# Residual mixture-of-experts feed-forwards around a gated recurrence and multi-head attention

A Trainium2 kernel in raw Bass, and a series of changes to it. Each change is traced through the code, then its result is given.

The kernel runs sixteen expert jobs, four stages over four chunks of 512 tokens. In each step the tensor engine multiplies gate, up and down weights kept as high and low halves, while the scalar, vector and Pool engines form, weight and split the hidden activations. Norms, routing, the recurrence and attention are cut into small pieces that every compute engine walks in one common slot order, three slots a step, between the expert matmuls. These pieces share the PSUM banks `pa`, `pb` and `pc`; `reader` records for each bank the semaphore count that `take` awaits before the next fill. All other ordering is by explicit semaphores, with `link` separating dependent instructions on one engine.

## The inputs

The reference program's inputs, by name, type and shape:

~~~text
L0_attn_x: float32 [8, 256, 128]
L0_attn_W_f: float32 [384, 128]
L0_attn_b_f: float32 [384]
L0_attn_W_down: float32 [128, 192]
L0_ffn_W_router: float32 [8, 128]
L0_ffn_W_gate: float32 [8, 512, 128]
L0_ffn_W_up: float32 [8, 512, 128]
L0_ffn_W_down: float32 [8, 128, 512]
L1_attn_Wq: float32 [128, 128]
L1_attn_bq: float32 [128]
L1_attn_Wk: float32 [128, 128]
L1_attn_bk: float32 [128]
L1_attn_Wv: float32 [128, 128]
L1_attn_bv: float32 [128]
L1_attn_Wo: float32 [128, 128]
L1_attn_bo: float32 [128]
L1_ffn_Wg: float32 [16, 128]
L1_ffn_W1: float32 [16, 128, 128]
L1_ffn_b1: float32 [16, 128]
L1_ffn_W2: float32 [16, 128, 128]
L1_ffn_b2: float32 [16, 128]
L1_ffn_W3: float32 [16, 128, 128]
L1_ffn_b3: float32 [16, 128]
~~~

## The kernel

This version passes the check below. Parts that the changes do not touch are left out, as marked.

~~~python
from contextlib import ExitStack
import numpy as np
import concourse.bass as bass
import concourse.mybir as mybir
P = 128
TOK = 2048
SEQ = 256
CH = 4
CT = TOK // CH
TI = CT // P
NB = CT // SEQ
D = 128
E0, F0, FB = 8, 512, 4
E1 = 16
GR = 4
H, HD = 16, 8
HG = 4
EH = 192
MROW = 28
SCALE = 1.0 / float(np.sqrt(np.float32(HD)))
EPS = 1e-5
S0N, S1N = E0 * FB, E1
LAG = 4
C_ID, C_IOTA, C_TRI, C_MLQ, C_MLK, C_POW, C_EPS = 0, 128, 144, 160, 161, 162, 166
C_MASK1, C_MASK2, C_END = 170, 298, 426
JOBS = [("F1", c) for c in range(CH)] + [("F2", c) for c in range(CH)] \
     + [("G1", c) for c in range(CH)] + [("G2", c) for c in range(CH)]
def job_of(stage, c):
    return JOBS.index((stage, c))
def first_step(j):
    return S0N * min(j, 8) + S1N * max(j - 8, 0)
def steps(j):
    return S0N if j < 8 else S1N
def norm_pieces(stage, c):
    return [(n, stage, c) for n in ("ln_stats", "ln_rstd", "ln_scale", "ln_transpose", "ln_hi", "ln_lo")]
def weigh_pieces(stage, c):
    names = ["route_logits"]
    names += ["f_top", "f_gap", "f_places", "f_gates"] if stage[0] == "F" else \
        ["g_exp", "g_sigmoid", "g_groups", "g_choose", "g_top", "g_places", "g_weights"]
    return [(n, stage, c) for n in names + ["route_transpose", "route_out"]]
def route_pieces(stage, c):
    return norm_pieces(stage, c) + weigh_pieces(stage, c)
def attention_pieces(c):
    units = NB * HG
    out = []
    for i in range(2 * HG):
        out += [("att_qk", c, i)] + ([("att_qk_hi", c, i - 1), ("att_qk_split", c, i - 1)] if i else [])
    out += [("att_v", c, 0), ("att_qk_hi", c, 2 * HG - 1), ("att_qk_split", c, 2 * HG - 1), ("att_v_out", c, 0)]
    out += [("att_keys", c, 0)]
    for p in range(3):
        out += [("att_max", c, 0, p), ("att_max_out", c, 0, p)]
    out += [("att_keys", c, 1), ("att_shift", c, 0), ("att_shift_out", c, 0)]
    tail = []
    for u in range(units):
        more = u + 1 < units
        body = [("att_exp", c, u, 0)]
        for p in range(3):
            body += [("att_max", c, u + 1, p)] * more + [("att_exp_out", c, u, p)]
            body += [("att_exp", c, u, p + 1)] * (p < 2) + [("att_max_out", c, u + 1, p)] * more
        body += [("att_keys", c, u + 2)] * (u + 2 < units)
        body += [("att_shift", c, u + 1), ("att_shift_out", c, u + 1)] * more
        if tail:
            mixed = []
            for k, piece in enumerate(body):
                mixed.append(piece)
                mixed += tail[k * len(tail) // len(body):(k + 1) * len(tail) // len(body)]
            body, tail = mixed, []
        out += body + [("att_pv", c, u), ("att_pv_out", c, u)]
        if (u + 1) % HG == 0:
            b = u // HG
            if b + 1 < NB:
                out += [("att_v", c, b + 1), ("att_v_out", c, b + 1)]
            for t in range(SEQ // P):
                tail += [(n, c, b, t) for n in ("att_gather", "att_norm", "att_turn", "att_turn_out", "att_out", "att_add")]
    return out + tail
def side_pieces(j):
    out = []
    if j < 3:
        out += route_pieces("F1", j + 1)
    if j == 0:
        return out
    stage, c = JOBS[j - 1]
    out += [("post_transpose", j - 1, 0), ("post_add", j - 1, 0)]
    if stage == "F1":
        out += norm_pieces("A", c)
        for k in range(2):
            out += [(n, c, k) for n in ("rec_project", "rec_gates", "rec_input", "rec_scan")]
        out += [("rec_down", c, 0), ("rec_add", c, 0)]
        out += route_pieces("F2", c)
    elif stage == "F2":
        out += route_pieces("G1", c)
    elif stage == "G1":
        out += norm_pieces("B", c) + attention_pieces(c) + route_pieces("G2", c)
    return out
NORMS = [("F1", 0)] + [(p[1], p[2]) for j in range(len(JOBS)) for p in side_pieces(j) if p[0] == "ln_stats"]
ROUTES = [x for x in NORMS if x[0] in ("F1", "F2", "G1", "G2")]
def build(nc, x_d, const_d, wf_d, wg_d, ws_d, wa_d, wfd_d, wo_d, bf_d, b13_d, b2_d, aug_d, bv_d, bo_d, out_d):
    f32, f32r, bf16, u32 = mybir.dt.float32, mybir.dt.float32r, mybir.dt.bfloat16, mybir.dt.uint32
    ALU, ACT, AX = mybir.AluOpType, mybir.ActivationFunctionType, mybir.AxisListType
    ctx = ExitStack()
    with ctx:
        def sb(name, shape, dt=f32):
            return ctx.enter_context(nc.sbuf_tensor(name, shape, dt))
        def ps(name):
            return ctx.enter_context(nc.psum_tensor(name, [P, 512], f32))
        def sem(name):
            return ctx.enter_context(nc.semaphore(name))
        x = sb("x", [P, CH * TI, D])
        w_hi = sb("w_hi", [P, E0, 3 * F0], f32r)
        w_lo = sb("w_lo", [P, E0, 3 * F0], f32r)
# ... lines 111 to 179 left out
        w_scr = nc.dram_tensor("w_scr", (len(JOBS), E1, CT), f32, kind="Internal").ap()
# ... lines 181 to 183 left out
        pa, pb, pc = ps("pa"), ps("pb"), ps("pc")
        consts_in, smalls_in, x_in = sem("consts_in"), sem("smalls_in"), [sem(f"x_in{i}") for i in range(CH)]
        staged = [sem(f"staged{i}") for i in range(2)]
        w_split = sem("w_split")
        ws_split = sem("ws_split")
        setup_dve = sem("setup_dve")
        dve_chain, pool_chain = sem("dve_chain"), sem("pool_chain")
        gate_mm, up_mm, down_mm = sem("gate_mm"), sem("up_mm"), sem("down_mm")
        silu_done, weighted, hid_done, hi_done, lo_done = (
            sem(n) for n in ("silu_done", "weighted", "hid_done", "hi_done", "lo_done"))
        wbc_in = [sem(f"wbc_in{i}") for i in range(4)]
        wTm_in, b2_mm = sem("wTm_in"), sem("b2_mm")
        y_out, y_turned, x_added = sem("y_out"), sem("y_turned"), sem("x_added")
        ln_mv, ln_rs, ln_nrm, ln_T, ln_hi, ln_lo = (
            sem(n) for n in ("ln_mv", "ln_rs", "ln_nrm", "ln_T", "ln_hi", "ln_lo"))
        lg_mm, lg_read, lg_act, act_exp, w_tm, wT_mm, wT_out, w_stored = (
            sem(n) for n in ("lg_mm", "lg_read", "lg_act", "act_exp", "w_tm", "wT_mm", "wT_out", "w_stored"))
        rec_mm, rec_sig, rec_h, rec_y, rec_x = (sem(n) for n in ("rec_mm", "rec_sig", "rec_h", "rec_y", "rec_x"))
        qk_mm, qk_rd, qk_res = sem("qk_mm"), sem("qk_rd"), sem("qk_res")
        v_mm, v_out = sem("v_mm"), sem("v_out")
        k_zero, k_apart = sem("k_zero"), sem("k_apart")
        s1_mm, s1_max, m_T, q_shift, s2_mm, s2_exp, pv_mm, pv_out = (
            sem(n) for n in ("s1_mm", "s1_max", "m_T", "q_shift", "s2_mm", "s2_exp", "pv_mm", "pv_out"))
        o_T, o_nrm, o_T2, o_T2out, att_y, att_x = (
            sem(n) for n in ("o_T", "o_nrm", "o_T2", "o_T2out", "att_y", "att_x"))
        stored = sem("stored")
        block = ctx.enter_context(nc.Block())
        smalls = [(wfd[:, :, :], wfd_d), (wo[:, :], wo_d), (bf[:, :], bf_d), (b13[:, :, :], b13_d), (b2[:, :], b2_d),
                  (bv[:, :], bv_d.to_broadcast([P, D])), (bo[:, :], bo_d)]
        def nth_norm(stage, c):
            return NORMS.index((stage, c)) + 1
        def nth_route(stage, c):
            return ROUTES.index((stage, c)) + 1
        def norm_target(stage, c):
            if stage in ("A", "B"):
                return a_hi[:, :], a_lo[:, :]
            return n_hi[:, c * CT:(c + 1) * CT], n_lo[:, c * CT:(c + 1) * CT]
        def x_ready(eng, stage, c):
            if stage == "F1":
                eng.wait_ge(x_in[c], 16)
            elif stage == "F2":
                eng.wait_ge(rec_x, c + 1)
            elif stage == "G2":
                eng.wait_ge(att_x, 4 * (c + 1))
            else:
                eng.wait_ge(x_added, {"A": 0, "G1": 4, "B": 8}[stage] + c + 1)
        def place(j):
            pieces = side_pieces(j)
            skip = 3 * (LAG + 1) if j else 0
            at = {}
            for k, piece in enumerate(pieces):
                at.setdefault(skip + k * (3 * steps(j) - skip) // len(pieces), []).append(piece)
            return at
        placed = [place(j) for j in range(len(JOBS))]
        def pieces_at(j, i, subs):
            return [piece for s in subs for piece in placed[j].get(3 * i + s, [])]
        @block.tensor
        def _(pe):
            def mm3(out, lh, ll, rh, rl, start=True, stop=True):
                nc.tensor.matmul(out, lh, rh, start=start, stop=False)
                nc.tensor.matmul(out, lh, rl, start=False, stop=False)
                return nc.tensor.matmul(out, ll, rh, start=False, stop=stop)
            reader = {"pa": None, "pb": None, "pc": None}
            def take(bank):
                if reader[bank] is not None:
                    pe.wait_ge(*reader[bank])
            def ln_transpose(stage, c):
                n = nth_norm(stage, c)
                pe.wait_ge(ln_nrm, n)
                take("pa")
                for t in range(TI):
                    last = nc.tensor.transpose(pa[:, t * P:(t + 1) * P], nrm[:, t, :], ident)
                last.then_inc(ln_T, 1)
                reader["pa"] = (ln_lo, n)
            def route_logits(stage, c):
                n = nth_norm(stage, c)
                e, off = (E0, 512) if stage[0] == "F" else (E1, 520)
                pe.wait_ge(ln_hi, n)
                pe.wait_ge(ln_lo, n)
                take("pb")
                for t in range(TI):
                    s = slice(c * CT + t * P, c * CT + (t + 1) * P)
                    last = mm3(pb[:, t * e:(t + 1) * e], n_hi[:, s], n_lo[:, s], ws_hi[:, off:off + e], ws_lo[:, off:off + e])
                last.then_inc(lg_mm, 1)
                reader["pb"] = (lg_read, nth_route(stage, c))
            def route_transpose(stage, c):
                n = nth_route(stage, c)
                e = E0 if stage[0] == "F" else E1
                pe.wait_ge(w_tm, n)
                take("pb")
                for t in range(TI):
                    last = nc.tensor.transpose(pb[0:e, t * P:(t + 1) * P], wtm[:, t, 0:e], ident)
                last.then_inc(wT_mm, 1)
                reader["pb"] = (wT_out, n)
            def post_transpose(j, _):
                pe.wait_ge(y_out, j + 1)
                take("pc")
                for t in range(TI):
                    last = nc.tensor.transpose(pc[:, t * P:(t + 1) * P], y_fm[:, t * P:(t + 1) * P], ident)
                last.then_inc(y_turned, 1)
                reader["pc"] = (x_added, j + 1)
            def rec_project(c, k):
                pe.wait_ge(ln_hi, nth_norm("A", c))
                pe.wait_ge(ln_lo, nth_norm("A", c))
                for i, (name, bank) in enumerate((("pa", pa), ("pb", pb))):
                    take(name)
                    o = (2 * k + i) * P
                    last = mm3(bank[:, :], ws_hi[:, o:o + P], ws_lo[:, o:o + P], a_hi[:, :], a_lo[:, :])
                    reader[name] = (rec_sig, 3 * (2 * c + k) + 2) if i == 0 else (rec_h, 2 * c + k + 1)
                last.then_inc(rec_mm, 1)
            def rec_down(c, _):
                pe.wait_ge(rec_h, 2 * (c + 1))
                take("pc")
                for t in range(TI):
                    s = slice(t * P, (t + 1) * P)
                    nc.tensor.matmul(pc[:, s], r_h[0][:, s], wfd[:, 0, :], start=True, stop=False)
                    last = nc.tensor.matmul(pc[:, s], r_h[1][0:EH - P, s], wfd[0:EH - P, 1, :], start=False, stop=True)
                last.then_inc(rec_y, 1)
                reader["pc"] = (rec_x, c + 1)
            def att_qk(c, i):
                if i == 0:
                    pe.wait_ge(ln_hi, nth_norm("B", c))
                    pe.wait_ge(ln_lo, nth_norm("B", c))
                    pe.wait_ge(w_split, E0 + 6)
                g, what = i // 2, i % 2
                name, bank = (("pa", pa), ("pb", pb))[what]
# ... lines 310 to 312 left out
                nc.tensor.matmul(bank[:, :], aug_hi[:, o:o + P], pos_r, start=False, stop=False)
                nc.tensor.matmul(bank[:, :], aug_lo[:, o:o + P], pos_r, start=False, stop=True).then_inc(qk_mm, 1)
                reader[name] = (qk_res, 8 * c + i + 1)
            def att_v(c, b):
                take("pc")
                for t in range(SEQ // P):
                    s = slice(b * SEQ + t * P, b * SEQ + (t + 1) * P)
                    last = mm3(pc[:, t * P:(t + 1) * P], a_hi[:, s], a_lo[:, s], wa_hi[:, 1024:1152], wa_lo[:, 1024:1152])
                last.then_inc(v_mm, 1)
                reader["pc"] = (v_out, 2 * c + b + 1)
            def att_max(c, u, p):
                b, g = divmod(u, HG)
                nth = 3 * (8 * c + u) + p
                name, bank = "pa", pa
                if p == 0:
                    pe.wait_ge(k_apart, 2 * (8 * c + u + 1))
                take(name)
                heads = range(4) if p == 0 else range(2 * p - 2, 2 * p)
                w = P if p == 0 else SEQ
                for i, h in enumerate(heads):
                    t0 = b * SEQ + (0 if p == 0 else P)
                    nc.tensor.matmul(bank[:, i * w:(i + 1) * w], q_r[:, g, t0:t0 + P],
                                     k_one[:, u % 2, h, 0:w], start=True, stop=False)
                    last = nc.tensor.matmul(bank[:, (i + 1) * w - P:(i + 1) * w], ident_b[:, :], mask1_b[:, :],
                                            start=False, stop=True)
                last.then_inc(s1_mm, 1)
                reader[name] = (s1_max, nth + 1)
            def att_shift(c, u):
                pe.wait_ge(s1_max, 3 * (8 * c + u + 1))
                take("pb")
                for t in range(SEQ // P):
                    last = nc.tensor.transpose(pb[:, t * P:(t + 1) * P], mpad[:, t, :], ident)
                last.then_inc(m_T, 1)
                reader["pb"] = (q_shift, 8 * c + u + 1)
            def att_exp(c, u, p):
                b, g = divmod(u, HG)
                nth = 3 * (8 * c + u) + p
                name, bank = "pb", pb
                if p == 0:
                    pe.wait_ge(q_shift, 8 * c + u + 1)
                take(name)
                heads = range(4) if p == 2 else range(2 * p, 2 * p + 2)
# ... lines 355 to 362 left out
                reader[name] = (s2_exp, nth + 1)
            def att_pv(c, u):
                b, g = divmod(u, HG)
                pe.wait_ge(s2_exp, 3 * (8 * c + u + 1))
                if g == 0:
                    pe.wait_ge(v_out, 2 * c + b + 1)
                take("pc")
                for h in range(4):
# ... lines 371 to 376 left out
                reader["pc"] = (pv_out, 8 * c + u + 1)
            def att_gather(c, b, t):
                k = 2 * (2 * c + b) + t
                pe.wait_ge(pv_out, 4 * (2 * c + b + 1))
                take("pc")
                for g in range(HG):
                    last = nc.tensor.transpose(pc[:, g * P:(g + 1) * P], o_pad[:, g, t * P:(t + 1) * P], ident)
                last.then_inc(o_T, 1)
                reader["pc"] = (o_nrm, k + 1)
            def att_turn(c, b, t):
                k = 2 * (2 * c + b) + t
                take("pc")
                nc.tensor.transpose(pc[:, 0:P], o_tm[:, :, :].rearrange("p h d -> p (h d)"), ident).then_inc(o_T2, 1)
                reader["pc"] = (o_T2out, k + 1)
            def att_out(c, b, t):
                k = 2 * (2 * c + b) + t
                take("pc")
                nc.tensor.matmul(pc[:, 0:P], o_fm[:, :], wo[:, :], start=True, stop=False)
                nc.tensor.matmul(pc[:, 0:P], ones_row[:, :], bo[:, :], start=False, stop=True).then_inc(att_y, 1)
                reader["pc"] = (att_x, k + 1)
# ... lines 397 to 400 left out
            def run(j, i, sub):
                for name, *args in pieces_at(j, i, [sub]):
                    if name in mine:
                        mine[name](*args)
            def weights(j, i):
                if j < 8:
                    e, f = divmod(i, FB)
                    part = lambda w, k: w[:, e, k * F0 + f * P:k * F0 + (f + 1) * P]
                    return [(part(w_hi, k), part(w_lo, k)) for k in range(3)], e + 1
                q, r = divmod(i, 4)
                part = lambda w, k: w[:, q, r * 3 * P + k * P:r * 3 * P + (k + 1) * P]
                return [(part(w_hi, k), part(w_lo, k)) for k in range(3)], E0 + q + 1
            def down(n):
                j = n // S0N if n < 8 * S0N else 8 + (n - 8 * S0N) // S1N
                i = n - first_step(j)
                if i == 0 and j:
                    pe.wait_ge(y_out, j)
                first = i == 0
                if first and j >= 8:
                    pe.wait_ge(wTm_in, 16 * (j - 7))
                    nc.tensor.matmul(pacc[:, :], b2[:, :], wTm[:, :], start=True, stop=False).then_inc(b2_mm, 1)
                    first = False
                w, _ = weights(j, i)
                pe.wait_ge(lo_done, n + 1)
                mm3(pacc[:, :], w[2][0], w[2][1], h_hi[:, n % 4, :], h_lo[:, n % 4, :], start=first,
                    stop=i == steps(j) - 1).then_inc(down_mm, 1)
            pe.wait_ge(consts_in, 16)
            pe.wait_ge(ws_split, 1)
            pe.wait_ge(setup_dve, 1)
            for name, *args in route_pieces("F1", 0):
                if name in mine:
                    mine[name](*args)
            for j in range(len(JOBS)):
                c = JOBS[j][1]
                s = slice(c * CT, (c + 1) * CT)
                pe.wait_ge(ln_lo, nth_norm(*JOBS[j]))
                for i in range(steps(j)):
                    n = first_step(j) + i
                    w, split = weights(j, i)
                    pe.wait_ge(w_split, split)
                    if n >= 2:
                        pe.wait_ge(silu_done, n - 1)
                    mm3(pg[n % 2][:, :], *w[0], n_hi[:, s], n_lo[:, s]).then_inc(gate_mm, 1)
                    run(j, i, 0)
                    if n >= 2:
                        pe.wait_ge(hid_done, n - 1)
                    mm3(pu[n % 2][:, :], *w[1], n_hi[:, s], n_lo[:, s]).then_inc(up_mm, 1)
                    run(j, i, 1)
# ... lines 449 to 456 left out
        def _(act):
            def ln_hi_part(stage, c):
                n = nth_norm(stage, c)
                act.wait_ge(ln_T, n)
                nc.scalar.activation(norm_target(stage, c)[0], pa[:, :], ACT.Copy).then_inc(ln_hi, 1)
            def f_gap(stage, c):
                act.wait_ge(lg_act, nth_route(stage, c))
                nc.scalar.activation(egap[:, :], gap[:, :], ACT.Exp).then_inc(act_exp, 1)
            def g_exp(stage, c):
                act.wait_ge(lg_mm, nth_route(stage, c))
                nc.scalar.activation(lg[:, :, :], pb[:, 0:TI * E1].rearrange("p (t e) -> p t e", t=TI), ACT.Exp,
                                     scale=-1.0).then_inc(lg_read, 1)
            def route_out(stage, c):
                n = nth_route(stage, c)
                e = E0 if stage[0] == "F" else E1
                act.wait_ge(wT_mm, n)
                if n > 1:
                    act.wait_ge(w_stored, 16 * (n - 1))
                nc.scalar.activation(wT[0:e, :], pb[0:e, :], ACT.Copy).then_inc(wT_out, 1)
                act.wait_ge(wT_out, n)
                act.dma_start(w_scr[job_of(stage, c), 0:e, :], wT[0:e, :]).then_inc(w_stored, 16)
            def rec_gates(c, k):
                m = 2 * c + k
                act.wait_ge(rec_mm, m + 1)
                if m:
                    act.wait_ge(rec_h, m)
                else:
                    act.wait_ge(w_split, E0)
                nc.scalar.activation(r_a, pa[:, :], ACT.Sigmoid, bias=bf_neg[:, 2 * k:2 * k + 1],
                                     scale=-1.0).then_inc(rec_sig, 1)
                nc.scalar.activation(r_z, pa[:, :], ACT.Sigmoid, bias=bf[:, 2 * k:2 * k + 1]).then_inc(rec_sig, 1)
                nc.scalar.activation(r_g, pb[:, :], ACT.Sigmoid, bias=bf[:, 2 * k + 1:2 * k + 2]).then_inc(rec_sig, 1)
            def att_qk_hi(c, i):
                g, what = i // 2, i % 2
                act.wait_ge(qk_mm, 8 * c + i + 1)
                nth = 8 * c + i
                if nth >= 2:
                    act.wait_ge(qk_res, nth - 1)
                nc.scalar.activation(qk_hi[:, i % 2, :], (pa, pb)[what][:, :], ACT.Copy).then_inc(qk_rd, 1)
            def att_keys(c, u):
                b, g = divmod(u, HG)
                act.wait_ge(qk_res, 8 * c + 2 * g + 2)
                act.wait_ge(k_zero, 1)
                if 8 * c + u >= 2:
                    act.wait_ge(s2_mm, 3 * (8 * c + u - 1))
                for h in (0, 1):
                    r = slice(32 * h, 32 * h + 32)
                    last = nc.scalar.activation(k_one[r, u % 2, h, :], k_r[r, g, b * SEQ:(b + 1) * SEQ].bitcast(f32), ACT.Copy)
                last.then_inc(k_apart, 1)
            def att_exp_out(c, u, p):
                nth = 3 * (8 * c + u) + p
                bank = pb
                act.wait_ge(s2_mm, nth + 1)
                if p == 0 and 8 * c + u:
                    act.wait_ge(pv_mm, 8 * c + u)
                nc.scalar.activation(prob[:, p * CT:(p + 1) * CT], bank[:, :], ACT.Exp, scale=SCALE).then_inc(s2_exp, 1)
            def att_pv_out(c, u):
                g = u % HG
                act.wait_ge(pv_mm, 8 * c + u + 1)
                if g == 0 and 8 * c + u:
                    act.wait_ge(o_T, 2 * ((8 * c + u) // HG))
                nc.scalar.activation(o_pad[:, g, :], pc[:, 0:SEQ], ACT.Copy).then_inc(pv_out, 1)
            def att_turn_out(c, b, t):
                k = 2 * (2 * c + b) + t
                act.wait_ge(o_T2, k + 1)
                if k:
                    act.wait_ge(att_y, k)
                nc.scalar.activation(o_fm[:, :], pc[:, 0:P], ACT.Copy).then_inc(o_T2out, 1)
# ... lines 525 to 527 left out
            def round_hidden(n):
                act.wait_ge(weighted, n + 1)
                if n >= 4:
                    act.wait_ge(down_mm, n - 3)
                nc.scalar.activation(h_hi[:, n % 4, :], hid[:, n % 4, :], ACT.Copy).then_inc(hi_done, 1)
            def take_sum(j):
                act.wait_ge(down_mm, first_step(j + 1))
                if j:
                    act.wait_ge(y_turned, j)
                nc.scalar.activation(y_fm[:, :], pacc[:, :], ACT.Copy).then_inc(y_out, 1)
            act.wait_ge(smalls_in, 16 * len(smalls))
            for name, *args in route_pieces("F1", 0):
                if name in mine:
# ... lines 541 to 560 left out
        def _(pool):
            chain = [0]
            def link(ins):
                chain[0] += 1
                ins.then_inc(pool_chain, 1)
                pool.wait_ge(pool_chain, chain[0])
            def ln_rstd(stage, c):
                n = nth_norm(stage, c)
                pool.wait_ge(ln_mv, n)
                link(nc.gpsimd.tensor_tensor(rstd[:, :], mv[:, :, 1], const[:, C_EPS:C_EPS + TI], ALU.add))
                nc.gpsimd.tensor_tensor(rstd[:, :], rstd[:, :], const[:, C_POW:C_POW + TI], ALU.pow).then_inc(ln_rs, 1)
            mine = dict(ln_rstd=ln_rstd)
            def run(j, i, subs):
                for name, *args in pieces_at(j, i, subs):
                    if name in mine:
                        mine[name](*args)
            pool.wait_ge(consts_in, 16)
            for name, *args in route_pieces("F1", 0):
                if name in mine:
                    mine[name](*args)
            for j in range(len(JOBS)):
                for i in range(steps(j)):
                    n = first_step(j) + i
                    run(j, i, (0,))
                    pool.wait_ge(hid_done, n + 1)
                    if j < 8:
                        load = n // FB
                    else:
                        load = 8 * E0 + (n - 8 * S0N)
                    pool.wait_ge(wbc_in[load % 4], 16 * (load // 4 + 1))
                    nc.gpsimd.tensor_tensor(hid[:, n % 4, :], hid[:, n % 4, :], wbc[:, load % 4, :],
                                            ALU.mult).then_inc(weighted, 1)
                    run(j, i, (1, 2))
        @block.vector
        def _(dve):
            chain = [0]
            def link(ins):
                chain[0] += 1
                ins.then_inc(dve_chain, 1)
                dve.wait_ge(dve_chain, chain[0])
            tt, ts = nc.vector.tensor_tensor, nc.vector.tensor_scalar
            def ln_stats(stage, c):
                n = nth_norm(stage, c)
                x_ready(dve, stage, c)
# ... lines 605 to 621 left out
            def ln_lo_part(stage, c):
                n = nth_norm(stage, c)
                dve.wait_ge(ln_hi, n)
                hi, lo = norm_target(stage, c)
                tt(lo, pa[:, :], hi.bitcast(f32), ALU.subtract).then_inc(ln_lo, 1)
            def top_of(values, e):
                for t in range(TI):
                    last = nc.vector.max(top[:, t, :], values[:, t, 0:e])
                link(last)
                for t in range(TI):
                    last = nc.vector.max_index(topi[:, t, :], top[:, t, :], values[:, t, 0:e])
                link(last)
                link(nc.vector.tensor_copy(topf[:, :, :], topi[:, :, :]))
            def places(e, k):
                iota = const[:, C_IOTA:C_IOTA + e].unsqueeze(1).unsqueeze(3).to_broadcast([P, TI, e, k])
                want = topf[:, :, 0:k].unsqueeze(2).to_broadcast([P, TI, e, k])
                link(tt(hot[:, :, 0:e, 0:k], iota, want, ALU.is_equal))
            def f_top(stage, c):
                n = nth_route(stage, c)
                dve.wait_ge(lg_mm, n)
                nc.vector.tensor_copy(lg[:, :, 0:E0], pb[:, 0:TI * E0].rearrange("p (t e) -> p t e", t=TI)).then_inc(lg_read, 1)
                dve.wait_ge(lg_read, n)
                top_of(lg, E0)
                tt(gap[:, :], top[:, :, 1], top[:, :, 0], ALU.subtract).then_inc(lg_act, 1)
            def f_places(stage, c):
                places(E0, 2)
            def f_gates(stage, c):
# ... lines 649 to 655 left out
                if n > 1:
                    dve.wait_ge(wT_mm, n - 1)
                nc.vector.tensor_reduce(wtm[:, :, 0:E0], hot[:, :, 0:E0, 0:2], AX.X, ALU.add).then_inc(w_tm, 1)
            def g_sigmoid(stage, c):
                n = nth_route(stage, c)
                dve.wait_ge(lg_read, n)
                link(ts(lg[:, :, :], lg[:, :, :], 1.0, None, ALU.add))
                link(nc.vector.reciprocal(sc[:, :, :], lg[:, :, :]))
# ... lines 664 to 675 left out
            def g_choose(stage, c):
                link(nc.vector.tensor_reduce(gsel[:, :, :], gcmp[:, :, :, :], AX.X, ALU.add))
                link(ts(gsel[:, :, :], gsel[:, :, :], 1.5, None, ALU.is_lt))
                link(ts(gsel1[:, :, :], gsel[:, :, :], 1.0, None, ALU.subtract))
                link(tt(m4, s4, gsel[:, :, :].unsqueeze(3).to_broadcast([P, TI, GR, 4]), ALU.mult))
                link(tt(m4, m4, gsel1[:, :, :].unsqueeze(3).to_broadcast([P, TI, GR, 4]), ALU.add))
            def g_top(stage, c):
                top_of(lg, E1)
            def g_places(stage, c):
                places(E1, 4)
            def g_weights(stage, c):
                n = nth_route(stage, c)
                link(nc.vector.tensor_reduce(lg[:, :, :], hot[:, :, :, :], AX.X, ALU.add))
                link(tt(sc[:, :, :], sc[:, :, :], lg[:, :, :], ALU.mult))
                link(nc.vector.tensor_reduce(den[:, :], sc[:, :, :], AX.X, ALU.add))
                link(nc.vector.reciprocal(gap[:, :], den[:, :]))
                link(ts(gap[:, :], gap[:, :], 2.5, None, ALU.mult))
                dve.wait_ge(wT_mm, n - 1)
                tt(wtm[:, :, :], sc[:, :, :], gap[:, :].unsqueeze(2).to_broadcast([P, TI, E1]), ALU.mult).then_inc(w_tm, 1)
            def post_add(j, _):
                c = JOBS[j][1]
                dve.wait_ge(y_turned, j + 1)
                xs = x[:, c * TI:(c + 1) * TI, :].rearrange("p t d -> p (t d)")
                nc.vector.scalar_tensor_tensor(xs, pc[:, :], 0.5, xs, ALU.mult, ALU.add).then_inc(x_added, 1)
            def rec_input(c, k):
                m = 2 * c + k
                dve.wait_ge(rec_sig, 3 * (m + 1))
                link(nc.vector.scalar_tensor_tensor(r_g, pb[:, :], bf_half[:, 2 * k + 1:2 * k + 2], r_g, ALU.add, ALU.max))
                link(tt(r_g, r_g, r_z, ALU.mult))
            def rec_scan(c, k):
                if c:
                    dve.wait_ge(rec_y, c)
                for b in range(NB):
                    s = slice(b * SEQ, (b + 1) * SEQ)
                    last = nc.vector.tensor_tensor_scan(r_h[k][:, s], r_a[:, s], r_g[:, s], 0.5, ALU.mult, ALU.add)
                last.then_inc(rec_h, 1)
            def rec_add(c, _):
                dve.wait_ge(rec_y, c + 1)
                xs = x[:, c * TI:(c + 1) * TI, :].rearrange("p t d -> p (t d)")
                tt(xs, pc[:, :], xs, ALU.add).then_inc(rec_x, 1)
            def att_qk_split(c, i):
                g, what = i // 2, i % 2
                dve.wait_ge(qk_rd, 8 * c + i + 1)
                if c:
                    dve.wait_ge(pv_mm, 8 * c)
                ml = const[:, (C_MLQ, C_MLK)[what]:(C_MLQ, C_MLK)[what] + 1]
                nc.vector.scalar_tensor_tensor((q_r, k_r)[what][:, g, :], qk_hi[:, i % 2, :].bitcast(f32), ml,
                                               (pa, pb)[what][:, :], ALU.mult, ALU.add).then_inc(qk_res, 1)
            def att_v_out(c, b):
                dve.wait_ge(v_mm, 2 * c + b + 1)
                if 2 * c + b:
                    dve.wait_ge(pv_mm, 4 * (2 * c + b))
                for t in range(SEQ // P):
                    last = tt(vpad[:, t, :, 0:HD], pc[:, t * P:(t + 1) * P].rearrange("p (h d) -> p h d", h=H),
                              bv[:, :].rearrange("p (h d) -> p h d", h=H), ALU.add)
                last.then_inc(v_out, 1)
            def att_keys(c, u):
                b, g = divmod(u, HG)
                dve.wait_ge(qk_res, 8 * c + 2 * g + 2)
                dve.wait_ge(k_zero, 1)
                if 8 * c + u >= 2:
                    dve.wait_ge(s2_mm, 3 * (8 * c + u - 1))
                for h in (2, 3):
                    r = slice(32 * h, 32 * h + 32)
                    last = nc.vector.tensor_copy(k_one[r, u % 2, h, :], k_r[r, g, b * SEQ:(b + 1) * SEQ])
                last.then_inc(k_apart, 1)
            def att_max_out(c, u, p):
                nth = 3 * (8 * c + u) + p
                bank = pa
                dve.wait_ge(s1_mm, nth + 1)
                if p == 0 and 8 * c + u:
                    dve.wait_ge(m_T, 8 * c + u)
                k, w = (4, P) if p == 0 else (2, SEQ)
                h0 = 0 if p < 2 else 2
                out = mpad[:, min(p, 1), :].rearrange("p (h r) -> p h r", r=32)[:, h0:h0 + k, MROW]
                nc.vector.tensor_reduce(out, bank[:, :].rearrange("p (h w) -> p h w", w=w), AX.X, ALU.max,
                                        negate=True).then_inc(s1_max, 1)
            def att_shift_out(c, u):
                b, g = divmod(u, HG)
                dve.wait_ge(m_T, 8 * c + u + 1)
                if 8 * c + u >= 2:
                    dve.wait_ge(s2_mm, 3 * (8 * c + u - 1))
                tt(qs_r[:, u % 2, :], pb[:, 0:SEQ], q_r[:, g, b * SEQ:(b + 1) * SEQ].bitcast(f32), ALU.add).then_inc(q_shift, 1)
            def att_norm(c, b, t):
                k = 2 * (2 * c + b) + t
                dve.wait_ge(o_T, k + 1)
                heads = pc[:, :].rearrange("p (h r) -> p h r", r=32)
                link(nc.vector.reciprocal(rden[:, :], heads[:, :, HD]))
                if k:
                    dve.wait_ge(o_T2, k)
                tt(o_tm[:, :, :], heads[:, :, 0:HD], rden[:, :].unsqueeze(2).to_broadcast([P, H, HD]), ALU.mult).then_inc(o_nrm, 1)
            def att_add(c, b, t):
                k = 2 * (2 * c + b) + t
                dve.wait_ge(att_y, k + 1)
                xs = x[:, c * TI + 2 * b + t, :]
                tt(xs, pc[:, 0:P], xs, ALU.add).then_inc(att_x, 1)
            mine = dict(ln_stats=ln_stats, ln_scale=ln_scale, ln_lo=ln_lo_part, f_top=f_top, f_places=f_places,
                        f_gates=f_gates, g_sigmoid=g_sigmoid, g_groups=g_groups, g_choose=g_choose, g_top=g_top,
# ... lines 774 to 776 left out
                        att_norm=att_norm, att_add=att_add)
            def run(j, i, subs):
                for name, *args in pieces_at(j, i, subs):
                    if name in mine:
                        mine[name](*args)
            def split_block(k, hi, lo, width):
                dve.wait_ge(staged[k % 2], 16 * (k // 2 + 1))
                src = arena[:, k % 2, 0:width]
                link(nc.vector.tensor_copy(hi, src))
                tt(lo, src, hi.bitcast(f32), ALU.subtract).then_inc(w_split, 1)
            dve.wait_ge(consts_in, 16)
            dve.wait_ge(smalls_in, 16 * len(smalls))
            nc.vector.tensor_copy(ident_b[:, :], ident)
            nc.vector.tensor_copy(mask1_b[:, :], const[:, C_MASK1:C_MASK1 + P])
# ... lines 791 to 794 left out
            nc.vector.memset(mpad[:, :, :], 0.0)
            nc.vector.memset(k_one[:, :, :, :].bitcast(f32), 0.0).then_inc(k_zero, 1)
            link(nc.vector.memset(ones_row[:, :], 1.0))
            nc.vector.memset(vpad[:, :, :, HD:HD + 1], 1.0).then_inc(setup_dve, 1)
# ... lines 799 to 821 left out
            def rest_of_hidden(n):
                dve.wait_ge(hi_done, n + 1)
                tt(h_lo[:, n % 4, :], hid[:, n % 4, :], h_hi[:, n % 4, :].bitcast(f32), ALU.subtract).then_inc(lo_done, 1)
            split_block(1, w_hi[:, 0, :], w_lo[:, 0, :], 3 * F0)
            for j in range(len(JOBS)):
                for i in range(steps(j)):
# ... lines 828 to 835 left out
                    else:
                        nc.vector.scalar_tensor_tensor(hid[:, n % 4, :], pu[n % 2][:, :], b13[:, 1, i:i + 1],
                                                       gate[:, n % 2, :], ALU.add, ALU.mult).then_inc(hid_done, 1)
                    run(j, i, (1, 2))
                    if n >= 2:
# ... lines 841 to 846 left out
        def _(sp):
            def load_x(c):
                sp.dma_start(x[:, c * TI:(c + 1) * TI, :],
                             x_d[c * CT:(c + 1) * CT, :].rearrange("(t p) d -> p t d", p=P)).then_inc(x_in[c], 16)
            def stage(k):
                if k == 2:
                    sp.wait_ge(ws_split, 1)
                if k >= 3:
                    sp.wait_ge(w_split, k - 2)
                if k == E0 + 1:
                    sp.wait_ge(rec_y, CH)
                src = ws_d if k == 0 else wf_d[k - 1] if k <= E0 else wg_d[k - E0 - 1] if k < E0 + 5 \
                    else wa_d if k == E0 + 5 else aug_d
                sp.dma_start(arena[0:src.shape[0], k % 2, 0:src.shape[1]], src).then_inc(staged[k % 2], 16)
            def store(j):
                c = JOBS[j][1]
                sp.wait_ge(x_added, j + 1)
                sp.dma_start(out_d[c * CT:(c + 1) * CT, :].rearrange("(t p) d -> p t d", p=P),
                             x[:, c * TI:(c + 1) * TI, :]).then_inc(stored, 16)
            sp.dma_start(const[:, :], const_d).then_inc(consts_in, 16)
            load_x(0)
            stage(0)
            for dst, src in smalls:
                sp.dma_start(dst, src).then_inc(smalls_in, 16)
            stage(1)
            stage(2)
            for c in range(1, CH):
                load_x(c)
            load = 0
            for j in range(len(JOBS)):
                sp.wait_ge(w_stored, 16 * nth_route(*JOBS[j]))
                if j >= 8:
                    if j > 8:
                        sp.wait_ge(b2_mm, j - 8)
                    sp.dma_start(wTm[:, :], w_scr[j]).then_inc(wTm_in, 16)
                for e in range(E0 if j < 8 else E1):
                    if load >= 4:
                        old = load - 4
                        done = FB * (old + 1) if old < 8 * E0 else 8 * S0N + old - 8 * E0 + 1
                        sp.wait_ge(weighted, done)
                    sp.dma_start(wbc[:, load % 4, :], w_scr[j, e:e + 1, :].to_broadcast([P, CT])).then_inc(wbc_in[load % 4], 16)
                    load += 1
                    if j == 0 and e + 3 <= E0:
                        stage(e + 3)
                    if j == 7 and e in (0, 1):
                        stage(E0 + 1 + e)
                    if j == 7 and e in (4, 5):
                        stage(E0 - 1 + e)
                    if j == 8 and e in (0, 1):
                        stage(E0 + 5 + e)
                if j >= 13:
                    store(j - 1)
            store(len(JOBS) - 1)
            sp.wait_ge(stored, 16 * CH)
def _constants():
    c = np.zeros((P, C_END), np.float32)
# ... lines 903 to 914 left out
def _by_head(w):
    lead = w.shape[:-1]
    out = np.zeros(lead + (HG, 4, 4, HD), np.float32)
    out[..., 0:3, :] = w.reshape(lead + (HG, 4, 1, HD))
    return out.reshape(lead + (HG * P,))
# ... lines 920 to 930 left out
def kernel(**inputs):
# ... lines 932 to 951 left out
    pos = np.stack([np.ones(CT, np.float32), np.tile(np.arange(SEQ, dtype=np.float32), NB)])
# ... lines 953 to 960 left out
    for name, a in arrays.items():
        feed[f"in_{name}"] = np.ascontiguousarray(a)
        args.append(nc.dram_tensor(f"in_{name}", a.shape, mybir.dt.from_np(a.dtype), kind="ExternalInput").ap())
    args.append(nc.dram_tensor("out_x", (TOK, D), mybir.dt.float32, kind="ExternalOutput").ap())
# ... lines 965 to 968 left out
~~~

## The check

Each version is built for the chip and then run in the instruction-level simulator with its race detector on. The run must end, and the outputs must be finite and agree with the reference within bounds. A version can fail by a data race (a PSUM bank conflict among them), a semaphore race, a deadlock, NaN or inf, wrong values, a read of memory that it has not written, or a refusal by the build. The simulator fills memory that was never written with NaN and refuses most reads of bytes that still belong to an earlier tile.

## Change 1, to the kernel above

This one passes the check and is taken as given; a later change starts from it.

~~~diff
--- before.py
+++ after.py
@@ -198,7 +198,7 @@
             sem(n) for n in ("ln_mv", "ln_rs", "ln_nrm", "ln_T", "ln_hi", "ln_lo"))
         lg_mm, lg_read, lg_act, act_exp, w_tm, wT_mm, wT_out, w_stored = (
             sem(n) for n in ("lg_mm", "lg_read", "lg_act", "act_exp", "w_tm", "wT_mm", "wT_out", "w_stored"))
-        rec_mm, rec_sig, rec_h, rec_y, rec_x = (sem(n) for n in ("rec_mm", "rec_sig", "rec_h", "rec_y", "rec_x"))
+        rec_mm, rec_sig, rec_read, rec_h, rec_y, rec_x = (sem(n) for n in ("rec_mm", "rec_sig", "rec_read", "rec_h", "rec_y", "rec_x"))
         qk_mm, qk_rd, qk_res = sem("qk_mm"), sem("qk_rd"), sem("qk_res")
         v_mm, v_out = sem("v_mm"), sem("v_out")
         k_zero, k_apart = sem("k_zero"), sem("k_apart")
~~~

## Change 2, on top of change 1

~~~diff
--- before.py
+++ after.py
@@ -289,7 +289,7 @@
                     take(name)
                     o = (2 * k + i) * P
                     last = mm3(bank[:, :], ws_hi[:, o:o + P], ws_lo[:, o:o + P], a_hi[:, :], a_lo[:, :])
-                    reader[name] = (rec_sig, 3 * (2 * c + k) + 2) if i == 0 else (rec_h, 2 * c + k + 1)
+                    reader[name] = (rec_sig, 3 * (2 * c + k) + 2) if i == 0 else (rec_read, 2 * c + k + 1)
                 last.then_inc(rec_mm, 1)
             def rec_down(c, _):
                 pe.wait_ge(rec_h, 2 * (c + 1))
@@ -700,7 +700,9 @@
             def rec_input(c, k):
                 m = 2 * c + k
                 dve.wait_ge(rec_sig, 3 * (m + 1))
-                link(nc.vector.scalar_tensor_tensor(r_g, pb[:, :], bf_half[:, 2 * k + 1:2 * k + 2], r_g, ALU.add, ALU.max))
+                nc.vector.scalar_tensor_tensor(r_g, pb[:, :], bf_half[:, 2 * k + 1:2 * k + 2], r_g, ALU.add,
+                                               ALU.max).then_inc(rec_read, 1)
+                dve.wait_ge(rec_read, m + 1)
                 link(tt(r_g, r_g, r_z, ALU.mult))
             def rec_scan(c, k):
                 if c:
~~~

The change has `rec_input`'s first instruction increment `rec_read`, replaces its `link` with a wait on that semaphore, and makes `rec_read` the release of `pb` after `rec_project`. Two things are to be checked: whether every read of `pb` by `rec_gates` and `rec_input` is complete once `rec_read` reaches `2 * c + k + 1`, and whether the multiply into `r_g` starts only after the first instruction has written `r_g`.

`pb` has two readers per projection. The third activation of `rec_gates` reads it and brings `rec_sig` to `3 * (m + 1)`; `rec_input` starts behind `dve.wait_ge(rec_sig, 3 * (m + 1))`, then reads `pb` in its `scalar_tensor_tensor`. That instruction carries `.then_inc(rec_read, 1)`, and the PSUM page of the Trainium skill states that an increment attached to an engine instruction fires on completion. One increment falls to each `m = 2 * c + k`, so `2 * c + k + 1` stands only after both reads of that projection. What follows, the multiply and `rec_scan`, reads `r_g`, `r_z` and `r_a`, not `pb`.

The multiply reads and writes `r_g`. Before it stands `dve.wait_ge(rec_read, m + 1)`; `rec_read` is m until the first instruction completes, because nothing else raises it. The wait therefore covers the same-engine read-after-write. `chain[0]` and the `dve_chain` increment are both skipped, so later `link` counts still match. The scalar engine refills `r_g` only behind `act.wait_ge(rec_h, m)`.

Verdict: it passes the check.

Result: the version passed the check.

## Change 3, on top of change 2

~~~diff
--- before.py
+++ after.py
@@ -289,7 +289,7 @@
                     take(name)
                     o = (2 * k + i) * P
                     last = mm3(bank[:, :], ws_hi[:, o:o + P], ws_lo[:, o:o + P], a_hi[:, :], a_lo[:, :])
-                    reader[name] = (rec_sig, 3 * (2 * c + k) + 2) if i == 0 else (rec_read, 2 * c + k + 1)
+                    reader[name] = (rec_sig, 3 * (2 * c + k) + 2) if i == 0 else (rec_h, 2 * c + k + 1)
                 last.then_inc(rec_mm, 1)
             def rec_down(c, _):
                 pe.wait_ge(rec_h, 2 * (c + 1))
~~~

The change makes the tensor engine's next use of `pb` after `rec_project` wait on `rec_h` again, while `rec_input` keeps incrementing and awaiting `rec_read`. Two things are to be checked: whether `rec_h` at `2 * c + k + 1` implies that all reads of `pb` are complete, and whether `rec_scan` can always raise `rec_h` without needing work queued behind that wait on the tensor engine.

`rec_gates` raises `rec_sig` to `3 * (m + 1)` with its read of `pb`, and `rec_input` waits for that count. Its first instruction reads `pb` and raises `rec_read`, the vector engine waits for `m + 1`, and `link` holds until the multiply is done. Only then comes `rec_scan`, whose last scan carries `last.then_inc(rec_h, 1)`, one per m. `rec_h` at `2 * c + k + 1` thus lies behind every read of `pb`.

`side_pieces` is one list, spread over 81 slots with 44 pieces in jobs 1 and 2 and 31 in jobs 3 and 4, so no two of these pieces share a slot. In job 1 `rec_scan` for k = 0 is in slot 59 and the next fill, `rec_project` for k = 1, in slot 61; for k = 1 they are slot 66 and `route_logits` in 83. The up matmul of the scan's own step precedes the refill on the tensor engine. `rec_scan`'s own wait, `rec_y` at c, is raised by the previous chunk's `rec_down`; the `rec_gates` that `rec_input` awaits lies in an earlier slot. Nothing behind the `take` is needed.

Verdict: it passes the check.

Result: the version passed the check.

## Change 4, on top of change 2

~~~diff
--- before.py
+++ after.py
@@ -73,26 +73,61 @@
             for t in range(SEQ // P):
                 tail += [(n, c, b, t) for n in ("att_gather", "att_norm", "att_turn", "att_turn_out", "att_out", "att_add")]
     return out + tail
-def side_pieces(j):
-    out = []
-    if j < 3:
-        out += route_pieces("F1", j + 1)
+def lanes(j):
+    done = (LAG + 1) / steps(j)
+    post = [("post_transpose", j - 1, 0), ("post_add", j - 1, 0)]
     if j == 0:
+        return [(0, 1, route_pieces("F1", 1) + route_pieces("F1", 2))]
+    if j <= 4:
+        c = j - 1
+        early = ("F1", 3) if j == 1 else ("F2", j - 2)
+        rec = [(n, c, k) for k in range(2) for n in ("rec_project", "rec_gates", "rec_input", "rec_scan")]
+        return [(0, done, norm_pieces(*early)), (done, 1, weigh_pieces(*early)),
+                (done, 1, post + norm_pieces("A", c) + rec + [("rec_down", c, 0), ("rec_add", c, 0)])]
+    if j == 5:
+        return [(0, .45, route_pieces("F2", 3)), (done, .45, post), (.45, 1, route_pieces("G1", 0))]
+    if j <= 8:
+        return [(done, 1, post + route_pieces("G1", j - 5))]
+    if j == 9:
+        return [(done, 1, post + norm_pieces("B", 0))]
+    if j <= 13:
+        c = j - 10
+        out = [(0, 1, attention_pieces(c)), (done, done + .05, post)]
+        if c:
+            out += [(done + .05, .6, norm_pieces("G2", c - 1)), (.6, 1, weigh_pieces("G2", c - 1))]
+        if c < CH - 1:
+            out += [(.6, 1, norm_pieces("B", c + 1))]
         return out
-    stage, c = JOBS[j - 1]
-    out += [("post_transpose", j - 1, 0), ("post_add", j - 1, 0)]
-    if stage == "F1":
-        out += norm_pieces("A", c)
-        for k in range(2):
-            out += [(n, c, k) for n in ("rec_project", "rec_gates", "rec_input", "rec_scan")]
-        out += [("rec_down", c, 0), ("rec_add", c, 0)]
-        out += route_pieces("F2", c)
-    elif stage == "F2":
-        out += route_pieces("G1", c)
-    elif stage == "G1":
-        out += norm_pieces("B", c) + attention_pieces(c) + route_pieces("G2", c)
+    if j == 14:
+        return [(0, .9, route_pieces("G2", 3)), (done, .9, post)]
+    return [(done, 1, post)]
+FILLS = dict(ln_transpose="a", route_logits="b", route_transpose="b", post_transpose="c", rec_project="ab",
+             rec_down="c", att_qk="ab", att_v="c", att_max="a", att_shift="b", att_exp="b", att_pv="c",
+             att_gather="c", att_turn="c", att_out="c")
+FREES = dict(ln_lo="a", f_top="b", g_exp="b", route_out="b", post_add="c", rec_input="ab", rec_add="c",
+             att_qk_split="ab", att_v_out="c", att_max_out="a", att_shift_out="b", att_exp_out="b", att_pv_out="c",
+             att_norm="c", att_turn_out="c", att_add="c")
+def banks(table, piece):
+    found = table.get(piece[0], "")
+    return found[piece[2] % 2] if found and piece[0] in ("att_qk", "att_qk_split") else found
+def place(j):
+    total = 3 * steps(j)
+    queues = [[(total * (a + (b - a) * k / len(pieces)), piece) for k, piece in enumerate(pieces)]
+              for a, b, pieces in lanes(j)]
+    held, out, now = {}, {}, 0.0
+    while any(queues):
+        free = [(q[0][0], n) for n, q in enumerate(queues)
+                if q and all(held.get(x, n) == n for x in banks(FILLS, q[0][1]))]
+        where, n = min(free)
+        piece = queues[n].pop(0)[1]
+        now = max(now, where)
+        held.update((x, n) for x in banks(FILLS, piece))
+        for x in banks(FREES, piece):
+            held.pop(x, None)
+        out.setdefault(min(int(now), total - 1), []).append(piece)
     return out
-NORMS = [("F1", 0)] + [(p[1], p[2]) for j in range(len(JOBS)) for p in side_pieces(j) if p[0] == "ln_stats"]
+PLACED = [place(j) for j in range(len(JOBS))]
+NORMS = [("F1", 0)] + [(p[1], p[2]) for at in PLACED for g in sorted(at) for p in at[g] if p[0] == "ln_stats"]
 ROUTES = [x for x in NORMS if x[0] in ("F1", "F2", "G1", "G2")]
 def build(nc, x_d, const_d, wf_d, wg_d, ws_d, wa_d, wfd_d, wo_d, bf_d, b13_d, b2_d, aug_d, bv_d, bo_d, out_d):
     f32, f32r, bf16, u32 = mybir.dt.float32, mybir.dt.float32r, mybir.dt.bfloat16, mybir.dt.uint32
@@ -227,16 +262,8 @@
                 eng.wait_ge(att_x, 4 * (c + 1))
             else:
                 eng.wait_ge(x_added, {"A": 0, "G1": 4, "B": 8}[stage] + c + 1)
-        def place(j):
-            pieces = side_pieces(j)
-            skip = 3 * (LAG + 1) if j else 0
-            at = {}
-            for k, piece in enumerate(pieces):
-                at.setdefault(skip + k * (3 * steps(j) - skip) // len(pieces), []).append(piece)
-            return at
-        placed = [place(j) for j in range(len(JOBS))]
         def pieces_at(j, i, subs):
-            return [piece for s in subs for piece in placed[j].get(3 * i + s, [])]
+            return [piece for s in subs for piece in PLACED[j].get(3 * i + s, [])]
         @block.tensor
         def _(pe):
             def mm3(out, lh, ll, rh, rl, start=True, stop=True):
~~~

The change schedules side work in parallel lanes, which `place` merges while tracking which lane holds each bank, and keeps the single semaphore `k_apart`. Two things are to be checked: whether `k_apart` at `2 * (8 * c + u + 1)` implies that both engines have written their heads of `k_one` for unit `u`, and whether each refill of `pa`, `pb` or `pc` awaits only work that can proceed without it.

`k_apart` has two incrementers: `att_keys` on the scalar engine writes heads 0 and 1, on the vector engine heads 2 and 3. Each waits on `qk_res`, `k_zero` and, only `if 8 * c + u >= 2:`, on `s2_mm`; neither waits for the other. In job 10 attention has 188 pieces over 48 slots: `att_keys` for unit 0 (piece 26) lands in slot 6, for unit 1 (piece 33) in slot 8, both in step 2. The gate matmul of step 2 precedes slot 6, so it orders nothing behind `att_max`. With `qk_res` at 6 the scalar engine can do both units and bring `k_apart` to 2 alone, while two splits still stand ahead of the vector engine's copy. The tensor engine's wait for 2 passes; `take("pa")` then asks only for `qk_res` at 7, so `att_max` can read four heads of `k_one`, two of them still without unit 0's keys.

After `rec_project`, `pb` is released by `rec_read`, raised in `rec_input`, the piece `FREES` lists; another lane's fill is placed only behind it. That place holds, but the count in `k_apart` does not identify its writers.

Verdict: it fails with a semaphore race.

Result: the version failed with a semaphore race.

~~~text
SemaphoreRace: PE (I-4418) waits for semaphore $156 k_apart >= 2, which can be met by DVE (I-15042) (incremented it to 1), Activation (I-9897) (incremented it to 2) and also by Activation (I-9897) (incremented it to 2), Activation (I-9901) (incremented it to 3): on hardware the wait may pass after either.
~~~
